# A change to a kernel

A Trainium2 kernel in Tile for eight cores. Each change is traced through the code before it is run; then its result is given, and at the end why.

## The inputs

From the reference program:

~~~python
kernel_name = 'mk_sandwich_d1_jaxref_r8_bd52fb'
_drawn_inputs = setup_float32
def setup_float32(seed: int=0):
    np.random.seed(seed)
    _w = jnp.asarray
    def _L0_attn_setup():
        import jax, jax.numpy as jnp
        import numpy as np
        B, S, E, H = (2, 256, 256, 16)
        NOPE, ROPE, VD = (128, 64, 128)
        QH = NOPE + ROPE
        LORA = 64
        ROPE_THETA = 10000.0
        EPS = 1e-06
        def _rope(xp, cos, sin):
            d2 = xp.shape[-1] // 2
            x1, x2 = (xp[..., :d2], xp[..., d2:])
            return jnp.concatenate([x1 * cos - x2 * sin, x2 * cos + x1 * sin], axis=-1)
        key = jax.random.key(0)
        ks = jax.random.split(key, 5)
        sd = lambda n: 1.0 / np.sqrt(n)
        return {'x': jax.random.normal(ks[0], (B, S, E), jnp.float32), 'wq': jax.random.normal(ks[1], (E, H * QH), jnp.float32) * sd(E), 'wkv_a': jax.random.normal(ks[2], (E, LORA + ROPE), jnp.float32) * sd(E), 'wkv_b': jax.random.normal(ks[3], (LORA, H * (NOPE + VD)), jnp.float32) * sd(LORA), 'wo': jax.random.normal(ks[4], (H * VD, E), jnp.float32) * sd(H * VD), 'kv_norm_scale': jnp.ones((LORA,), jnp.float32)}
    _L0_attn_in = _L0_attn_setup()
    def _L0_ffn_setup():
        import jax, jax.numpy as jnp
        import numpy as np
        B, S, H = (1, 128, 256)
        F = 128
        E = 16
        K = 2
        NS = 1
        ROUTE_SCALE = 1.0
        key = jax.random.key(0)
        ks = jax.random.split(key, 8)
        def w(k, shape, fan_in):
            return jax.random.normal(k, shape, jnp.float32) * fan_in ** (-0.5)
        return {'hidden_states': jax.random.normal(ks[0], (B, S, H), jnp.float32), 'gate_w': w(ks[1], (H, E), H), 'expert_bias': jnp.zeros((E,), jnp.float32), 'shared_gate_w': w(ks[2], (H, F * NS), H), 'shared_up_w': w(ks[3], (H, F * NS), H), 'shared_down_w': w(ks[4], (F * NS, H), F * NS), 'experts_gate_up': w(ks[5], (E, H, 2 * F), H), 'experts_down': w(ks[6], (E, F, H), F)}
    _L0_ffn_in = _L0_ffn_setup()
    _d = {'L0_attn_x': _L0_attn_in['x'], 'L0_attn_wq': _L0_attn_in['wq'], 'L0_attn_wkv_a': _L0_attn_in['wkv_a'], 'L0_attn_wkv_b': _L0_attn_in['wkv_b'], 'L0_attn_wo': _L0_attn_in['wo'], 'L0_attn_kv_norm_scale': _L0_attn_in['kv_norm_scale'], 'L0_ffn_gate_w': _L0_ffn_in['gate_w'], 'L0_ffn_expert_bias': _L0_ffn_in['expert_bias'], 'L0_ffn_shared_gate_w': _L0_ffn_in['shared_gate_w'], 'L0_ffn_shared_up_w': _L0_ffn_in['shared_up_w'], 'L0_ffn_shared_down_w': _L0_ffn_in['shared_down_w'], 'L0_ffn_experts_gate_up': _L0_ffn_in['experts_gate_up'], 'L0_ffn_experts_down': _L0_ffn_in['experts_down']}
    _x0 = _d['L0_attn_x']
    _d['L0_attn_x'] = jax.random.normal(jax.random.fold_in(jax.random.key(0), 1), (1, 2048, 256), dtype=_x0.dtype)
    del _x0
    return _d
def setup_float32(seed=0):
    import zlib
    import numpy as np
    out = dict(_drawn_inputs(seed))
    spreads = {'L0_attn_kv_norm_scale': (1.0, 0.2), 'L0_ffn_expert_bias': (0.0, 0.1)}
    factors = {}
    for name, (base, spread) in spreads.items():
        noise = np.random.default_rng([zlib.crc32(name.encode()), seed]).standard_normal(out[name].shape)
        drawn = base * np.exp(spread * noise) if base else spread * noise
        out[name] = jnp.asarray(drawn.astype(out[name].dtype))
    for name, factor in factors.items():
        out[name] = (out[name] * factor).astype(out[name].dtype)
    return out
def setup_inputs():
    return {k: jnp.asarray(v).astype(jnp.bfloat16) for k, v in setup_float32(0).items()}
~~~

## The kernel

This version passes the check below.

~~~python
import numpy as np
from concourse import mybir, bass
BF = mybir.dt.bfloat16
FH = mybir.dt.float16
F32 = mybir.dt.float32
U32 = mybir.dt.uint32
AF = mybir.ActivationFunctionType
ALU = mybir.AluOpType
CORES = ("core_a", "core_b", "hbm")
GROUPS = [list(range(8))]
SCALE = 192.0 ** -0.5
LIMIT = 60.0
def input_shard_spec():
    return {
        "L0_attn_wkv_b": (None, CORES),
        "L0_attn_wo": (CORES, None),
    }
def _tables():
    inv = 1.0 / 10000.0 ** (np.arange(0, 64, 2) / 64.0)
    qc = np.zeros((8, 128, 2, 256), np.float32)
    kc = np.zeros((8, 128, 2, 2, 64), np.float32)
    mk = np.zeros((8, 128, 16), np.float32)
    for c in range(8):
        tok = 8 * np.arange(256) + c
        ang = tok[:, None] * inv[None]
        cos = np.cos(ang)
        sin = np.sin(ang)
        cc = np.concatenate([cos, cos], 1)
        ss = np.concatenate([-sin, sin], 1)
        qc[c, :, 0] = np.concatenate([cc.T, cc.T], 0)
        qc[c, :, 1] = np.concatenate([ss.T, ss.T], 0)
        kc[c, :, 0] = cc.reshape(2, 128, 64).transpose(1, 0, 2)
        kc[c, :, 1] = ss.reshape(2, 128, 64).transpose(1, 0, 2)
        R, r = np.divmod(np.arange(128), 16)
        mk[c] = (8 * r + R)[:, None] <= (8 * np.arange(16) + c)[None]
    return qc, kc, mk
def kernel(tc, ins, outs):
    nc = tc.nc
    x = ins["L0_attn_x"][0]
    wq, wkva, wkvb, wo = ins["L0_attn_wq"], ins["L0_attn_wkv_a"], ins["L0_attn_wkv_b"], ins["L0_attn_wo"]
    out = outs[0][0]
    qc, kc, mk = _tables()
    d_qc = nc.inline_tensor(qc.astype(np.float16), name="c_qc")
    d_kc = nc.inline_tensor(kc.astype(np.float16), name="c_kc")
    d_mk = nc.inline_tensor(mk.astype(np.float16), name="c_mk")
    d_id = nc.inline_tensor(np.eye(128).astype(np.float16), name="c_id")
    d_cb = nc.dram_tensor("d_cb", [16, 128], FH)
    pid = nc.sync.partition_id()
    ET = mybir.EngineType
    with tc.sbuf_pool(name="w", bufs=1) as wp, tc.sbuf_pool(name="work", bufs=2) as kp, \
            tc.manual_schedule(engines={ET.PE, ET.DVE, ET.Activation, ET.Pool}):
        p1 = tc.psum_pool(name="ps", bufs=2)
        pp = p1.__enter__()
        p0 = tc.psum_pool(name="ps0", bufs=4)
        pq0 = p0.__enter__()
        wa = wp.tile([128, 2, 192], BF, name="wa")
        nc.scalar.dma_start(out=wa[:, :, 0:128], in_=wkva.rearrange("(c p) n -> p c n", p=128))
        ident = wp.tile([128, 128], FH, name="ident")
        nc.scalar.dma_start(out=ident[:], in_=d_id[:, :])
        wbo = wp.tile([64, 512], BF, name="wbo")
        nc.scalar.dma_start(out=wbo[:], in_=wkvb[:, :])
        kvs = wp.tile([128, 64], BF, name="kvs")
        nc.scalar.dma_start(out=kvs[:], in_=ins["L0_attn_kv_norm_scale"][:].partition_broadcast(128))
        xo = wp.tile([128, 2, 256], BF, name="xo")
        nc.sync.dma_start(out=xo[:], in_=x.rearrange("(t p c) e -> c p t e", c=8, t=2)[bass.ds(pid, 1)].rearrange("o p t e -> (o p) t e"))
        wqo = wp.tile([128, 2, 384], BF, name="wqo")
        nc.sync.dma_start(out=wqo[:], in_=wq.rearrange("(c p) n -> p c n", p=128)[:, :, bass.ds(pid * 384, 384)])
        wpe = wp.tile([128, 2, 2, 16, 64], BF, name="wpe")
        wqv = wq.rearrange("(c p) (h d) -> p c h d", p=128, d=192)
        nc.sync.dma_start(out=wpe[:, 0, 0], in_=wqv[:, 0, :, 128:192])
        tk = wp.tile([128, 2, 2, 64], FH, name="tk")
        nc.sync.dma_start(out=tk[:], in_=d_kc[bass.ds(pid, 1)].rearrange("o p a t d -> (o p) a t d"))
        nc.sync.dma_start(out=wpe[:, 1, 0], in_=wqv[:, 1, :, 128:192])
        tq = wp.tile([128, 2, 256], FH, name="tq")
        nc.sync.dma_start(out=tq[:], in_=d_qc[bass.ds(pid, 1)].rearrange("o p a t -> (o p) a t"))
        msk = wp.tile([128, 16], FH, name="msk")
        nc.sync.dma_start(out=msk[:], in_=d_mk[bass.ds(pid, 1)].rearrange("o p a -> (o p) a"))
        woo = wp.tile([128, 2, 256], BF, name="woo")
        nc.sync.dma_start(out=woo[:], in_=wo.rearrange("(h p) e -> p h e", p=128))
        V = wp.tile([128, 16, 65], FH, name="V")
        norms = wp.tile([128, 2], F32, name="norms")
        allnorms = wp.tile([128, 8, 2], F32, name="allnorms")
        sq = wp.tile([128, 32, 128], BF, name="sq")
        nq = wp.tile([128, 8], F32, name="nq")
        nc.gpsimd.memset(V[:, :, 64:65], 1.0)
        ones = wp.tile([128, 2], BF, name="ones")
        nc.gpsimd.memset(ones[:], 1.0)
        warm = wp.tile([128, 512], FH, name="warm")
        nc.vector.memset(warm[:], 0.0)
        pre = wp.tile([128, 1], F32, name="pre")
        nc.scalar.activation(pre[:], warm[:, 0:1], AF.Sqrt)
        epsb = wp.tile([128, 2], F32, name="epsb")
        nc.gpsimd.memset(epsb[:, 0:1], 1e-5)
        nc.gpsimd.memset(epsb[:, 1:2], 1e-6)
        lnn = [0]
        lnst = []
        for k in range(6):
            st = wp.tile([128, 9], F32, name=f"lnst{k}")
            nc.gpsimd.memset(st[:, 6:8], 0.0)
            nc.gpsimd.memset(st[:, 8:9], 256e-5)
            lnst.append(st)
        mhalf = wp.tile([128, 2], F32, name="mhalf")
        nc.gpsimd.memset(mhalf[:], -0.5)
        gw = wp.tile([128, 2, 16], BF, name="gw")
        eb = wp.tile([128, 16], BF, name="eb")
        eb2 = wp.tile([128, 16], F32, name="eb2")
        sgu = wp.tile([128, 2, 256], BF, name="sgu")
        egu = wp.tile([128, 16, 2, 256], BF, name="egu")
        edn = wp.tile([128, 17, 256], BF, name="edn")
        edc = wp.tile([128, 17, 256], FH, name="edc")
        edm = wp.tile([128, 17], F32, name="edm")
        def late_loads(after):
            def ld(out, in_):
                i = nc.sync.dma_start(out=out, in_=in_)
                tc.add_manual_dep(i.ins, after.ins.name, mybir.DependencyInfo(mybir.DependencyClass.Sync, mybir.DependencyReason.DATA), reason="load after the exchanges")
            ld(gw[:], ins["L0_ffn_gate_w"].rearrange("(c p) n -> p c n", p=128))
            ld(eb[:], ins["L0_ffn_expert_bias"][:].partition_broadcast(128))
            ld(sgu[:, :, 0:128], ins["L0_ffn_shared_gate_w"].rearrange("(c p) n -> p c n", p=128))
            ld(sgu[:, :, 128:256], ins["L0_ffn_shared_up_w"].rearrange("(c p) n -> p c n", p=128))
            ld(edn[:, 16], ins["L0_ffn_shared_down_w"][:, :])
            egv = ins["L0_ffn_experts_gate_up"].rearrange("e (c p) n -> p e c n", p=128)
            edv = ins["L0_ffn_experts_down"].rearrange("e p n -> p e n")
            for q in range(4):
                ld(egu[:, 4 * q:4 * q + 4], egv[:, 4 * q:4 * q + 4])
                ld(edn[:, 4 * q:4 * q + 4], edv[:, 4 * q:4 * q + 4])
        def bank(dt=F32, n=512):
            return pp.tile([128, n], dt, tag="m", name="m")
        def bank0(dt=F32, n=512):
            return pq0.tile([128, n], dt, tag="b", name="b")
        def ybank(b, dt=F32, n=512):
            return pp.tile([128, n], dt, tag=f"a{b}", name=f"a{b}", bufs=1)
        def pair(dt=F32, tag="S"):
            return pS.tile([128, 2, 512 if dt is F32 else 1024], dt, tag=tag, name=tag)
        WL = wp.tile([128, 8, 256], FH, name="WL")
        KT = wp.tile([128, 8, 256], FH, name="KT")
        WVO = wp.tile([128, 8, 256], FH, name="WVO")
        every = [wp.tile([128, 8, 256], BF, name=f"every{t}") for t in range(2)]
        def send(cc, i, dst, src):
            cc.remote_dma_broadcast_einops(dst, src, remote_sem=cc.sems[i], repeat="R p f -> S p R f")
            cc.wait_inc(cc.sems[i], 16, acquire=[dst])
        c0 = tc.collective(replica_groups=GROUPS, shared_outs=[WL[:], KT[:], WVO[:]], sems=3)
        cc0 = c0.__enter__()
        def idle(n, wps):
            for _ in range(n):
                nc.tensor.matmul(wps[:], warm[:, 0:128], warm[:], start=True, stop=True)
        idle(10, bank())
        identb = wp.tile([128, 128], BF, name="identb")
        nc.vector.tensor_copy(identb[:], ident[:])
        pW = ybank(0, BF, 1024)
        pWv = pW[:, 0:512].rearrange("p (h c k) -> p h c k", h=2, c=2)
        pW2 = ybank(1, BF, 1024)
        for k in range(4):
            nc.tensor.transpose(pW2[:, 64 * k:64 * k + 64], wbo[:, 128 * k:128 * k + 128], identb[0:64, 0:64])
        for h in range(2):
            for c in range(2):
                nc.tensor.transpose(pWv[:, h, c], wqo[:, c, 192 * h:192 * h + 128], identb[:])
        xn = wp.tile([128, 2, 256], FH, name="xn")
        mv0 = wp.tile([128, 2, 2], F32, name="mv0")
        rs0 = wp.tile([128, 2], F32, name="rs0")
        for t in range(2):
            st = kp.tile([128, 6], F32, tag="st", name="st", bufs=4)
            nc.vector.bn_stats(st[:], xo[:, t])
            nc.vector.bn_aggr(mv0[:, t], st[:])
            nc.scalar.activation(rs0[:, t:t + 1], mv0[:, t, 1:2], AF.Sqrt, bias=epsb[:, 0:1])
        wbT = wp.tile([128, 4, 64], BF, name="wbT")
        pT = [bank0(FH, 1024)[:, 0:256].rearrange("p (c k) -> p c k", c=2) for _ in range(2)]
        xnT = wp.tile([128, 2, 256], FH, name="xnT")
        wqT = wp.tile([128, 2, 2, 128], BF, name="wqT")
        nc.scalar.copy(wqT[:].rearrange("p h c k -> p (h c k)"), pW[:, 0:512])
        nc.scalar.copy(wbT[:].rearrange("p a k -> p (a k)"), pW2[:, 0:256])
        nc.gpsimd.tensor_copy(wa[:, :, 128:160], wa[:, :, 96:128])
        nc.gpsimd.tensor_copy(wa[:, :, 160:192], wa[:, :, 64:96])
        def swap(c):
            nc.gpsimd.tensor_copy(wpe[:, c, 1, :, 0:32], wpe[:, c, 0, :, 32:64])
            nc.gpsimd.tensor_copy(wpe[:, c, 1, :, 32:64], wpe[:, c, 0, :, 0:32])
        swap(0)
        for t in range(2):
            nc.vector.reciprocal(rs0[:, t:t + 1], rs0[:, t:t + 1])
            nc.vector.tensor_scalar(xn[:, t], xo[:, t], mv0[:, t, 0:1], rs0[:, t:t + 1], ALU.subtract, ALU.mult)
            for c in range(2):
                nc.tensor.transpose(pT[t][:, c], xn[:, t, 128 * c:128 * c + 128], ident[:])
        pK = [bank0()[:, 0:192] for _ in range(2)]
        pF = bank()
        pFv = pF[:, 0:256].rearrange("p (c h l) -> p c h l", c=2, h=2)
        for t in range(2):
            nc.vector.tensor_copy(xnT[:, :, 128 * t:128 * t + 128], pT[t])
            for c in range(2):
                nc.tensor.matmul(pK[t], xnT[:, c, 128 * t:128 * t + 128], wa[:, c], start=(c == 0), stop=(c == 1))
            if t == 0:
                for c in range(2):
                    for h in range(2):
                        nc.tensor.matmul(pFv[:, c, h], wqT[:, h, c], wbT[:, 2 * h], start=True, stop=True)
        ms = wp.tile([128, 2], F32, name="ms")
        junk = wp.tile([128, 2, 64], F32, name="junk")
        rk = wp.tile([128, 2], F32, name="rk")
        Kd = wp.tile([128, 2, 128], FH, name="Kd")
        kt1 = wp.tile([128, 2, 64], F32, name="kt1")
        kt2 = wp.tile([128, 2, 64], F32, name="kt2")
        myWL = wp.tile([128, 256], FH, name="myWL")
        for t in range(2):
            nc.scalar.activation(junk[:, t], pK[t][:, 0:64], AF.Square, accum_out=ms[:, t:t + 1])
            nc.vector.tensor_tensor(kt1[:, t], pK[t][:, 64:128], tk[:, 0, t], ALU.mult)
            nc.vector.tensor_tensor(kt2[:, t], pK[t][:, 128:192], tk[:, 1, t], ALU.mult)
        nc.scalar.copy(myWL[:], pF[:, 0:256])
        WLv = WL[:].rearrange("p r (c l) -> p r c l", c=2)
        send(cc0, 0, WL[:], myWL[:])
        nc.scalar.activation(rk[:], ms[:], AF.Sqrt, bias=epsb[:, 1:2], scale=1.0 / 64)
        nc.scalar.activation(pre[:], ms[:, 0:1], AF.Exp, scale=0.0)
        nc.vector.reciprocal(rk[:], rk[:])
        for t in range(2):
            nc.vector.scalar_tensor_tensor(Kd[:, t, 0:64], pK[t][:, 0:64], rk[:, t:t + 1], kvs[:], ALU.mult, ALU.mult)
        nc.vector.tensor_tensor(Kd[:, :, 64:128], kt1[:], kt2[:], ALU.add)
        swap(1)
        QT = wp.tile([128, 16, 2, 8, 16], FH, name="QT")
        def rope_mm(t, b4, a):
            ps = bank() if t else bank0()
            for q in range(4):
                hp = 4 * b4 + q
                for c in range(2):
                    nc.tensor.matmul(ps[:, 128 * q:128 * q + 128], wpe[:, c, a, 2 * hp:2 * hp + 2].rearrange("p h d -> p (h d)"),
                                     xnT[:, c, 128 * t:128 * t + 128], start=(c == 0), stop=(c == 1))
            return ps
        def rope_mul(t, a, src):
            tx = kp.tile([128, 4, 128], FH, tag=f"t{a}", name=f"t{a}")
            nc.vector.tensor_tensor(tx[:], src.rearrange("p (q j) -> p q j", q=4),
                                    tq[:, a, 128 * t:128 * t + 128].unsqueeze(1).to_broadcast([128, 4, 128]), ALU.mult)
            return tx
        def rope_add(t, b4, tt, hh, eng, g0=0, gs=8):
            v = [z[64 * hh:64 * hh + 64].rearrange("p q (g r) -> p q g r", g=8)[:, :, g0:g0 + gs] for z in tt]
            eng.tensor_tensor(QT[64:128, 8 * t + g0:8 * t + g0 + gs, hh, 4 * b4:4 * b4 + 4, :].rearrange("p g q r -> p q g r"), v[0], v[1], ALU.add)
        def lat_mm(t, b4):
            ps = bank() if t else ybank(b4)
            for q in range(4):
                hp = 4 * b4 + q
                for c in range(2):
                    nc.tensor.matmul(ps[:, 128 * q:128 * q + 128], WLv[:, hp, c], xnT[:, c, 128 * t:128 * t + 128], start=(c == 0), stop=(c == 1))
            return ps
        def lat_out(t, b4, ps, hh, copy, gs=8, g0=0):
            copy(QT[0:64, 8 * t + g0:8 * t + g0 + gs, hh, 4 * b4:4 * b4 + 4, :].rearrange("p g q r -> p q g r"),
                 ps[64 * hh:64 * hh + 64].rearrange("p (q g r) -> p q g r", q=4, g=8)[:, :, g0:g0 + gs])
        pa0 = rope_mm(0, 0, 0)
        pKT = bank0(FH, 1024)
        for t in range(2):
            nc.tensor.transpose(pKT[:, 128 * t:128 * t + 128], Kd[:, t], ident[:])
        myK = wp.tile([128, 256], FH, name="myK")
        nc.vector.tensor_copy(myK[:], pKT[:, 0:256])
        send(cc0, 1, KT[:], myK[:])
        pb0 = rope_mm(0, 0, 1)
        tt = [rope_mul(0, 0, pa0[:]), rope_mul(0, 1, pb0[:])]
        rope_add(0, 0, tt, 1, nc.gpsimd)
        rope_add(0, 0, tt, 0, nc.vector)
        tt = []
        for a in range(2):
            pz = rope_mm(0, 1, a)
            hold = pb0
            raw = kp.tile([128, 512], FH, tag="raw", name="raw")
            nc.scalar.copy(raw[:], pz[:])
            tt.append(rope_mul(0, a, raw[:]))
        tt01 = tt
        for hh in range(2):
            rope_add(0, 1, tt01, hh, nc.vector, 0, 4)
        pl = [lat_mm(0, 0), lat_mm(0, 1)]
        for b4 in range(2):
            for hh in range(2):
                lat_out(0, b4, pl[b4], hh, nc.scalar.copy, 4, 0)
        KB = wp.tile([128, 16, 128], FH, name="KB")
        def kcopy(s):
            return nc.vector.tensor_copy(KB[:, 4 * s:4 * s + 4].rearrange("p g (r j) -> p g r j", r=8),
                                         KT[:].rearrange("p r (g j) -> p g r j", g=16)[:, 4 * s:4 * s + 4])
        for b4 in range(2):
            for hh in range(2):
                lat_out(0, b4, pl[b4], hh, nc.scalar.copy, 4, 4)
        pV = bank()
        for h in range(2):
            nc.tensor.matmul(pV[64 * h:64 * h + 64, 0:256], wbT[:, 2 * h + 1], woo[:, h], start=True, stop=True, tile_position=(0, 64 * h))
        pr0 = rope_mm(1, 0, 0)
        nc.tensor.matmul(hold[:, 0:128], warm[0:64, 0:128], QT[0:64, 3, 0].rearrange("p q r -> p (q r)"), start=True, stop=True)
        kcopy(0)
        for hh in range(2):
            rope_add(0, 1, tt01, hh, nc.vector, 4, 4)
        myVO = wp.tile([128, 256], FH, name="myVO")
        stv = kp.tile([128, 6], F32, tag="st", name="st", bufs=4)
        nc.vector.bn_stats(stv[:], pV[:, 0:256])
        mvv = kp.tile([128, 2], F32, tag="mv", name="mv", bufs=4)
        nc.vector.bn_aggr(mvv[:], stv[:])
        nc.vector.tensor_scalar(myVO[:], pV[:, 0:256], mvv[:, 0:1], None, ALU.subtract)
        kc_ = kcopy(1)
        send(cc0, 2, WVO[:], myVO[:])
        c0.__exit__(None, None, None)
        late_loads(kc_)
        p0.__exit__(None, None, None)
        p2 = tc.psum_pool(name="pS", bufs=2, reuse_waits="tile")
        pS = p2.__enter__()
        def vmake():
            for s in range(4):
                pVt = bank(FH, 1024)
                for kb in range(4):
                    nc.tensor.transpose(pVt[:, 64 * kb:64 * kb + 64], KB[0:64, 4 * s + kb], ident[0:64, 0:64])
                nc.vector.tensor_copy(V[:, 4 * s:4 * s + 4, 0:64], pVt[:, 0:256].rearrange("p (k d) -> p k d", k=4))
                yield
        xoc = wp.tile([128, 2, 256], F32, name="xoc")
        OT = wp.tile([128, 8, 16, 16], FH, name="OT")
        def full(s, kb):
            return [(s, kb, 4 * s, 4 * s + 4, 0)]
        def tri(s):
            d = 4 * s
            return full(s, d), [(s, d + 3, d + 3, d + 4, 0), (s, d + 1, d + 1, d + 2, 256), (s, d + 1, d + 2, d + 4, 512)]
        tiles = []
        SGF = [0]
        for s in range(4):
            F = [full(s, kb) for kb in range(4 * s)]
            A, B = tri(s)
            C = [(z, 4 * z + 2, g, g + 1, 256 * (z - s) + 512 * (g % 2)) for g_ in (2, 3) for z in (s, s + 1) for g in (4 * z + g_,)]
            tiles += [[A, B, C], F[:1] + [A] + F[1:2] + [B] + F[2:], F[:1] + [A] + F[1:2] + [B] + F[2:3] + [C] + F[3:], F[:1] + [A] + F[1:2] + [B] + F[2:]][s]
            SGF.append(len(tiles))
        accs = {}
        Ps = {}
        later = []
        def s_step(i):
            S = pair()
            Sf = S[:].rearrange("p a b -> p (a b)")
            for s, kb, g0, g1, col in tiles[i]:
                for g in range(g0, g1, 2):
                    w = 256 * min(2, g1 - g)
                    nc.tensor.matmul(Sf[:, col:col + w], KB[:, kb],
                                     QT[:, g:g + w // 256].rearrange("p g x q r -> p (g x q r)"), start=True, stop=True)
                    col += w
            P = kp.tile([128, 1024], BF, tag="P", name="P", bufs=6)
            nc.scalar.activation(P[:], Sf[:], AF.Exp, scale=SCALE)
            Ps[i] = P
        def mask(i):
            m = 256 * sum(kb == g0 for s, kb, g0, g1, col in tiles[i])
            if m:
                pd = Ps[i][:, 0:m].rearrange("p (q r) -> p q r", r=16)
                nc.vector.tensor_tensor(pd, pd, msk[:].unsqueeze(1).to_broadcast([128, m // 16, 16]), ALU.mult)
        def av_step(i):
            s = next(z for z in range(4) if i < SGF[z + 1])
            first, last = i == SGF[s], i == SGF[s + 1] - 1
            if first:
                accs[s] = [ybank(b) for b in range(2)]
            P = Ps.pop(i)
            chunks = [(P, z, kb, g, hx, col + 256 * (g - g0) + 128 * hx) for z, kb, g0, g1, col in tiles[i] for g in range(g0, g1) for hx in range(2)]
            if not first:
                chunks.sort(key=lambda z: z[2] == z[3])
            if first:
                chunks += later
                later.clear()
            seen = set()
            for P, z, kb, g, hx, col in chunks:
                if z != s:
                    later.append((P, z, kb, g, hx, col))
                    continue
                b, o = (g - 4 * s) // 2, ((g % 2) * 2 + hx) * 65
                nc.tensor.matmul(accs[s][b][:, o:o + 65], P[:, col:col + 128], V[:, kb],
                                 start=(first and b not in seen), stop=last, skip_group_check=True)
                seen.add(b)
        Os = {}
        def norm(s):
            recs = []
            for b in range(2):
                av = accs[s][b][:, 0:260].rearrange("p (q c) -> p q c", c=65)
                rec = kp.tile([128, 4, 1], F32, tag="rec", name="rec")
                nc.vector.reciprocal(rec[:], av[:, :, 64:65])
                recs.append((av, rec))
            O = Os[s] = kp.tile([128, 4, 128], FH, tag="O", name="O")
            for b, (av, rec) in enumerate(recs):
                nc.vector.tensor_tensor(O[:, 2 * b:2 * b + 2].rearrange("p a (h l) -> p (a h) l", h=2), av[:, :, 0:64], rec[:].to_broadcast([128, 4, 64]), ALU.mult)
        def zbank(dt=F32, n=512):
            return pS.tile([128, n], dt, tag="z", name="z", bufs=4)
        def otr(s, pool=None):
            O = Os.pop(s)
            pO = zbank(FH, 1024) if s == 3 and pool is None else bank(FH, 1024)
            for gi in range(4):
                nc.tensor.transpose(pO[:, 128 * gi:128 * gi + 128], O[:, gi], ident[:])
            nc.vector.tensor_copy(OT[:, :, 4 * s:4 * s + 4].rearrange("p q g r -> p g q r"),
                                  pO[:, 0:512].rearrange("p (g q r) -> p g q r", g=4, q=8))
        yo = wp.tile([128, 2, 256], BF, name="yo")
        outv = out.rearrange("(t p c) e -> p t c e", t=2, c=8)
        X1, X2T, CB = {}, {}, {}
        def ln_stats(src):
            st = lnst[lnn[0] % 6]
            lnn[0] += 1
            nc.vector.bn_stats(st[:, 0:6], src)
            mv = kp.tile([128, 2], F32, tag="mv", name="mv", bufs=4)
            nc.vector.bn_aggr(mv[:], st[:])
            rs = kp.tile([128, 1], F32, tag="rs", name="rs", bufs=4)
            nc.gpsimd.tensor_tensor(rs[:], mv[:, 1:2], mhalf[:, 0:1], ALU.pow)
            return rs
        def front(t):
            pa = bank()
            for hp in range(8):
                nc.tensor.matmul(pa[:, 0:256], OT[:, hp, 8 * t:8 * t + 8].rearrange("p g r -> p (g r)"), WVO[:, hp], start=(hp == 0), stop=(hp == 7))
                if not t:
                    yield
            rs = ln_stats(pa[:, 0:256])
            yield 0
            x1c = kp.tile([128, 256], FH, tag="x1c", name="x1c")
            nc.vector.scalar_tensor_tensor(x1c[:], pa[:, 0:256], rs[:], xoc[:, t], ALU.mult, ALU.add)
            rs2 = ln_stats(x1c[:])
            yield 1
            dg = kp.tile([128, 128], FH, tag="dg", name="dg")
            nc.vector.tensor_scalar(dg[:], ident[:], rs2[:], None, ALU.mult)
            p2 = bank()
            for c in range(2):
                nc.tensor.matmul(p2[:, 128 * c:128 * c + 128], x1c[:, 128 * c:128 * c + 128], dg[:], start=True, stop=True)
            x2T = X2T[t] = kp.tile([128, 2, 128], FH, tag="x2T", name="x2T")
            nc.vector.tensor_copy(x2T[:].rearrange("p c k -> p (c k)"), p2[:, 0:256])
            yield 2
            pr = bank()
            for c in range(2):
                nc.tensor.matmul(pr[:, 0:16], x2T[:, c], gw[:, c], start=(c == 0), stop=(c == 1))
            sc = kp.tile([128, 16], F32, tag="sc", name="sc")
            nc.scalar.activation(sc[:], pr[:, 0:16], AF.Tanh, scale=0.5)
            yield 3
            bs = kp.tile([128, 16], F32, tag="bs", name="bs")
            nc.vector.tensor_tensor(bs[:], sc[:], eb2[:], ALU.add)
            m8 = kp.tile([128, 8], F32, tag="m8", name="m8")
            nc.vector.max(m8[:], bs[:])
            nc.vector.memset(m8[:, 2:8], 3e38)
            rp = kp.tile([128, 16], F32, tag="rp", name="rp")
            nc.vector.match_replace(out=rp[:], in_to_replace=m8[:], in_values=bs[:], imm_value=-3e38)
            s1 = kp.tile([128, 16], F32, tag="s1", name="s1")
            nc.gpsimd.tensor_scalar(s1[:], sc[:], 1.0, 0.5, ALU.add, ALU.mult)
            yield 4
            dn = kp.tile([128, 1], F32, tag="dn", name="dn")
            cs = kp.tile([128, 16], F32, tag="cs", name="cs")
            nc.vector.scalar_tensor_tensor(cs[:], rp[:], -1e38, s1[:], ALU.is_lt, ALU.mult, accum_out=dn[:])
            nc.vector.tensor_scalar(dn[:], dn[:], 1e-20, None, ALU.add)
            cb = CB[t] = kp.tile([128, 16], FH, tag="cb", name="cb")
            nc.vector.reciprocal(dn[:], dn[:])
            nc.vector.tensor_scalar(cb[:], cs[:], dn[:], None, ALU.mult)
            x1 = X1[t] = kp.tile([128, 256], F32, tag="x1", name="x1")
            nc.vector.tensor_scalar(x1[:], x1c[:], mv0[:, t, 0:1], None, ALU.add)
            yield 5
        def combrows(t, q, eng):
            if q == 0:
                CB[t, 0] = kp.tile([128, 16, 128], FH, tag="cB", name="cB")
            pc = bank()
            for e in range(4):
                nc.tensor.matmul(pc[:, 128 * e:128 * e + 128], CB[t][:, 4 * q + e:4 * q + e + 1].to_broadcast([128, 128]), ident[:], start=True, stop=True)
            dst = CB[t, 0][:, 4 * q:4 * q + 4].rearrange("p e k -> p (e k)")
            (nc.scalar.copy if eng == "act" else nc.vector.tensor_copy)(dst, pc[:])
        def xmm(t, es, a, z=None):
            z = zbank() if z is None else z
            for i, e in enumerate(es):
                for c in range(2):
                    w = egu[:, e, c, 128 * a:128 * a + 128] if e < 16 else sgu[:, c, 128 * a:128 * a + 128]
                    nc.tensor.matmul(z[:, 128 * i:128 * i + 128], w, X2T[t][:, c], start=(c == 0), stop=(c == 1))
            return z
        def gate(t, es, zg=None):
            n = 128 * len(es)
            zg = xmm(t, es, 0) if zg is None else zg
            sg = kp.tile([128, 512], FH, tag="sg", name="sg", bufs=4)
            nc.scalar.activation(sg[:, 0:n], zg[:, 0:n], AF.Silu)
            return t, es, sg
        def mulu(t, es, sg, zu):
            n = 128 * len(es)
            hb = kp.tile([128, 512], FH, tag="hb", name="hb", bufs=4)
            nc.vector.tensor_tensor(hb[:, 0:n], sg[:, 0:n], zu[:, 0:n], ALU.mult)
            return t, es, hb
        def weigh(t, es, hb, eng):
            if es[0] == 16:
                return t, es, hb
            h = kp.tile([128, 512], FH, tag="h", name="h", bufs=6)
            eng.tensor_tensor(h[:], hb[:], CB[t, 0][:, es[0]:es[0] + 4].rearrange("p e k -> p (e k)"), ALU.mult)
            return t, es, h
        def down(py, t, es, h):
            for i, e in enumerate(es):
                nc.tensor.matmul(py[:, 0:256], h[:, 128 * i:128 * i + 128], edc[:, e], start=(e == 16), stop=(e == 15))
        def centre(e0, e1, eng):
            m = edm[:, e0:e1]
            nc.vector.tensor_reduce(m, edn[:, e0:e1], mybir.AxisListType.X, ALU.add)
            nc.vector.tensor_scalar(m, m, 1.0 / 256, None, ALU.mult)
            eng.tensor_tensor(edc[:, e0:e1], edn[:, e0:e1], m.unsqueeze(2).to_broadcast([128, e1 - e0, 256]), ALU.subtract)
        def touch(hb):
            tch = kp.tile([128, 1], FH, tag="tch", name="tch")
            nc.gpsimd.tensor_copy(tch[:], hb[2][:, 0:1])
        def finish(t, py, rs3=None):
            rs3 = ln_stats(py) if rs3 is None else rs3
            nc.vector.scalar_tensor_tensor(yo[:, t], py, rs3[:], X1[t][:], ALU.mult, ALU.add)
            parts = [slice(32 * h, 32 * h + 32) for h in range(4)] if t else [slice(0, 128)]
            for h, r in enumerate(parts):
                send(cc1, t + h, every[t][r], yo[r, t])
            for r in parts:
                nc.sync.dma_start(out=outv[r, t], in_=every[t][r])
        v = vmake()
        G = [[16]] + [[4 * q + e for e in range(4)] for q in range(4)]
        s_step(0)
        s_step(1)
        next(v)
        r1 = [rope_mul(1, 0, pr0[:])]
        for s in range(2, 4):
            kcopy(s)
        s_step(2)
        mask(0)
        f0 = front(0)
        at0 = {18: 0, 20: 1, 23: 2, 24: 3, 25: 4, 26: 5}
        last = len(tiles) - 1
        def rope1(k):
            a = k % 2
            if a == 0:
                r1.clear()
            r1.append(rope_mul(1, a, rope_mm(1, k // 2, a)[:]))
            if a:
                for hh in range(2):
                    rope_add(1, k // 2, r1, hh, nc.gpsimd if hh and k == 1 else nc.vector)
        def squares(k):
            src = QT[:].rearrange("p g x q r -> p (g x) (q r)")[:, 4 * k:4 * k + 4]
            nc.gpsimd.tensor_tensor(sq[:, 4 * k:4 * k + 4], src, src, ALU.mult)
        def knorms():
            k2 = kp.tile([128, 2, 128], F32, tag="k2", name="k2")
            for t in range(2):
                nc.vector.scalar_tensor_tensor(k2[:, t], Kd[:, t], 1.0, Kd[:, t], ALU.mult, ALU.mult, accum_out=nq[:, 4 + t:5 + t])
            nc.vector.tensor_reduce(norms[:, 1:2], nq[:, 4:6], mybir.AxisListType.X, ALU.max)
        def qnorms(k):
            pn = bank()
            for j in range(8):
                nc.tensor.matmul(pn[:, j:j + 1], sq[:, 8 * k + j], ones[:, 0:1], start=True, stop=True)
            nc.vector.tensor_reduce(nq[:, k:k + 1], pn[:, 0:8], mybir.AxisListType.X, ALU.max)
        def bound():
            mx = kp.tile([128, 2], BF, tag="mx", name="mx")
            nc.vector.tensor_reduce(mx[:], allnorms[:].rearrange("p r k -> p k r"), mybir.AxisListType.X, ALU.max)
            yield
            pm = bank()
            for k in range(2):
                nc.tensor.matmul(pm[0:1, 128 * k:128 * k + 128], mx[:, k:k + 1], identb[:], start=True, stop=True)
            yield
            m2 = kp.tile([1, 2], F32, tag="m2", name="m2")
            nc.vector.tensor_reduce(m2[:], pm[0:1, 0:256].rearrange("p (k j) -> p k j", k=2), mybir.AxisListType.X, ALU.max)
            nc.vector.tensor_scalar(m2[:, 0:1], m2[:, 0:1], m2[:, 1:2], None, ALU.mult)
            nc.vector.tensor_scalar(safe[:], m2[:, 0:1], (LIMIT / SCALE) ** 2, None, ALU.is_le)
            yield
        safe = wp.tile([1, 1], mybir.dt.int32, name="safe")
        bnd = bound()
        for i in range(len(tiles)):
            if i + 3 <= last:
                s_step(i + 3)
            if i in (2, 7, 12):
                next(v)
            if i < last:
                mask(i + 1)
            av_step(i)
            if i == 14:
                qnorms(3)
            if 14 <= i <= 17:
                next(f0)
                next(f0)
            if i + 1 in SGF:
                norm(SGF.index(i + 1) - 1)
            if i in (0, 2, 3):
                rope1(max(i, 1))
            if i in (0, 1):
                b4 = i
                ps = lat_mm(1, b4)
                for hh in range(2):
                    lat_out(1, b4, ps, hh, nc.scalar.copy)
            if i in (8, 10, 21):
                otr({8: 0, 10: 1, 21: 2}[i])
            if i in (13, 14):
                nc.gpsimd.tensor_scalar(xoc[:, i - 13], xo[:, i - 13], mv0[:, i - 13, 0:1], None, ALU.subtract)
            if i == 13:
                nc.vector.tensor_scalar(eb2[:], eb[:], 2.0, None, ALU.mult)
            if i in at0:
                next(f0)
            if 5 <= i <= 12:
                squares(i - 5)
            if i == 9:
                knorms()
            if i in (9, 11, 13):
                qnorms((i - 9) // 2)
            if i == 15:
                c1 = tc.collective(replica_groups=GROUPS, shared_outs=[allnorms[:], every[0][:], every[1][:]], sems=6)
                cc1 = c1.__enter__()
            if i == 16:
                nc.vector.tensor_reduce(norms[:, 0:1], nq[:, 0:4], mybir.AxisListType.X, ALU.max)
                send(cc1, 5, allnorms[:], norms[:])
            if i == 31:
                z16 = bank()
                xmm(0, G[0], 0, z16[:, 0:128])
                xmm(0, G[0], 1, z16[:, 256:384])
            if i == 32:
                za = xmm(0, G[1], 0, bank())
            if i == 27:
                pc = bank(FH, 1024)
                nc.tensor.transpose(pc[0:16, 0:128], CB[0][:], ident[:])
                cbT = kp.tile([16, 128], FH, tag="cbT", name="cbT")
                nc.vector.tensor_copy(cbT[:], pc[0:16, 0:128])
                nc.sync.dma_start(out=d_cb[:, :], in_=cbT[:])
                CB[0, 0] = kp.tile([128, 16, 128], FH, tag="cB", name="cB")
                nc.sync.dma_start(out=CB[0, 0][:].rearrange("p e k -> p (e k)"), in_=d_cb[:, :].flatten().partition_broadcast(128))
            if i in (27, 28, 29):
                next(bnd)
            if i in (12, 13, 14, 15, 16, 22, 27, 28, 29):
                q = (12, 13, 14, 15, 16, 22, 27, 28, 29).index(i)
                centre(2 * q, min(17, 2 * q + 2), nc.gpsimd)
        p2.__exit__(None, None, None)
        p2 = tc.psum_pool(name="pz", bufs=4, reuse_waits="tile")
        pS = p2.__enter__()
        V_, P_ = nc.vector, nc.gpsimd
        g16, u16 = gate(0, G[0], z16[:, 0:128]), z16[:, 256:384]
        ga = gate(0, G[1], za)
        ua = xmm(0, G[1], 1)
        otr(3)
        gb = gate(0, G[2])
        h16 = mulu(*g16, u16)
        ha = mulu(*ga, ua)
        wa0 = weigh(*ha, P_)
        f1 = front(1)
        next(f1)
        ub = xmm(0, G[2], 1)
        hb_ = mulu(*gb, ub)
        wb0 = weigh(*hb_, P_)
        next(f1)
        py0 = ybank(0)
        down(py0, *h16)
        gc, uc = gate(0, G[3]), xmm(0, G[3], 1)
        down(py0, *wa0)
        hc = mulu(*gc, uc)
        gd, ud = gate(0, G[4]), xmm(0, G[4], 1)
        next(f1)
        wc0 = weigh(*hc, P_)
        down(py0, *wb0)
        hd = mulu(*gd, ud)
        next(f1)
        g1 = [gate(1, G[0])]
        u1 = [xmm(1, G[0], 1)]
        m1 = [mulu(*g1[0], u1[0])]
        g1.append(gate(1, G[1]))
        u1.append(xmm(1, G[1], 1))
        next(f1)
        wd0 = weigh(*hd, P_)
        down(py0, *wc0)
        next(f1)
        g1.append(gate(1, G[2]))
        down(py0, *wd0)
        u1.append(xmm(1, G[2], 1))
        m1.append(mulu(*g1[1], u1[1]))
        combrows(1, 0, "act")
        combrows(1, 1, "act")
        touch(m1[1])
        w1 = [m1[0], weigh(*m1[1], P_)]
        m1.append(mulu(*g1[2], u1[2]))
        rs0_ = ln_stats(py0[:, 0:256])
        g1.append(gate(1, G[3]))
        u1.append(xmm(1, G[3], 1))
        w1.append(weigh(*m1[2], P_))
        combrows(1, 2, "act")
        m1.append(mulu(*g1[3], u1[3]))
        finish(0, py0[:, 0:256], rs0_)
        g1.append(gate(1, G[4]))
        u1.append(xmm(1, G[4], 1))
        combrows(1, 3, "act")
        w1.append(weigh(*m1[3], V_))
        m1.append(mulu(*g1[4], u1[4]))
        py1 = ybank(1)
        for q in range(4):
            down(py1, *w1[q])
        w1.append(weigh(*m1[4], V_))
        down(py1, *w1[4])
        finish(1, py1[:, 0:256])
        c1.__exit__(None, None, None)
        p2.__exit__(None, None, None)
        p1.__exit__(None, None, None)
        ok = nc.values_load(safe[0:1, 0:1], min_val=0, max_val=1)
        with tc.If(ok == 0, preferred_fallthrough_block=True, label="shift"):
            p1 = tc.psum_pool(name="qs", bufs=1)
            pq = p1.__enter__()
            pp = pq
            mq = kp.tile([128, 8, 16], FH, tag="mq", name="mq")
            nc.vector.tensor_copy(mq[:], msk[:].unsqueeze(1).to_broadcast([128, 8, 16]))
            pm = pq.tile([128, 512], F32, tag="m", name="m")
            nc.tensor.matmul(pm[:, 0:128], mq[:].rearrange("p q r -> p (q r)"), ident[:], start=True, stop=True)
            neg = kp.tile([128, 128], F32, tag="neg", name="neg")
            nc.vector.tensor_scalar(neg[:], pm[:, 0:128], 1.0, 1e30, ALU.subtract, ALU.mult)
            KBf = KB[:].rearrange("p k j -> p (k j)")
            for s in range(4):
                O = Os[s] = kp.tile([128, 4, 128], FH, tag="O", name="O")
                for gi in range(4):
                    g = 4 * s + gi
                    n = 128 * g + 128
                    for hx in range(2):
                        S = pq.tile([128, 2048], F32, tag="S", name="S")
                        for k0 in range(0, n, 512):
                            k1 = min(n, k0 + 512)
                            nc.tensor.matmul(S[:, k0:k1], QT[:, g, hx].rearrange("p q r -> p (q r)"), KBf[:, k0:k1], start=True, stop=True)
                        nc.vector.tensor_tensor(S[:, n - 128:n], S[:, n - 128:n], neg[:], ALU.add)
                        nm = kp.tile([128, 1], F32, tag="nm", name="nm")
                        nc.vector.tensor_reduce(nm[:], S[:, 0:n], mybir.AxisListType.X, ALU.max)
                        nc.vector.tensor_scalar(nm[:], nm[:], -SCALE, None, ALU.mult)
                        Pq = kp.tile([128, 2048], BF, tag="Pq", name="Pq")
                        nc.scalar.activation(Pq[:, 0:n], S[:, 0:n], AF.Exp, scale=SCALE, bias=nm[:])
                        PT = kp.tile([128, 16, 128], BF, tag="PT", name="PT")
                        for k0 in range(0, g + 1, 8):
                            k1 = min(g + 1, k0 + 8)
                            pt = pq.tile([128, 1024], BF, tag="T", name="T", bufs=2)
                            for kb in range(k0, k1):
                                nc.tensor.transpose(pt[:, 128 * (kb - k0):128 * (kb - k0) + 128], Pq[:, 128 * kb:128 * kb + 128], identb[:])
                            nc.vector.tensor_copy(PT[:, k0:k1].rearrange("p k q -> p (k q)"), pt[:, 0:128 * (k1 - k0)])
                        acc = pq.tile([128, 512], F32, tag="acc", name="acc")
                        for kb in range(g + 1):
                            nc.tensor.matmul(acc[:, 0:65], PT[:, kb], V[:, kb], start=(kb == 0), stop=(kb == g))
                        rc = kp.tile([128, 1], F32, tag="rc", name="rc")
                        nc.vector.reciprocal(rc[:], acc[:, 64:65])
                        nc.vector.tensor_scalar(O[:, gi, 64 * hx:64 * hx + 64], acc[:, 0:64], rc[:], None, ALU.mult)
                otr(s, pq)
            p1.__exit__(None, None, None)
            p1 = tc.psum_pool(name="ps2", bufs=2)
            pp = p1.__enter__()
            p2 = tc.psum_pool(name="pz2", bufs=4)
            pS = p2.__enter__()
            c1 = tc.collective(replica_groups=GROUPS, shared_outs=[every[0][:], every[1][:]], sems=6)
            cc1 = c1.__enter__()
            for t in range(2):
                for _ in front(t):
                    pass
                for q in range(4):
                    combrows(t, q, "dve")
                py = ybank(t)
                for es in G:
                    g_ = gate(t, es)
                    h_ = mulu(*g_, xmm(t, es, 1))
                    down(py, *weigh(*h_, V_))
                finish(t, py[:, 0:256])
            c1.__exit__(None, None, None)
            p2.__exit__(None, None, None)
            p1.__exit__(None, None, None)
~~~

## The check

Each version is built for the chip and then run in the instruction-level simulator with its race detector on. The run must end, and the outputs must be finite and agree with the reference within bounds. A version can fail by a data race, a semaphore race, a deadlock, NaN or inf, wrong values, a read of memory that it has not written, or a refusal by the build. The simulator fills memory that was never written with NaN and refuses most reads of bytes that still belong to an earlier tile. Tile gives a tile its slot at its first write; tiles of one tag take their slots in the order in which the code first writes them, while other ready work may be reordered; a deadlock over slots is found when the kernel is built.

## Change 1, to the kernel above

~~~diff
--- before.py
+++ after.py
@@ -44,6 +44,7 @@
     d_kc = nc.inline_tensor(kc.astype(np.float16), name="c_kc")
     d_mk = nc.inline_tensor(mk.astype(np.float16), name="c_mk")
     d_id = nc.inline_tensor(np.eye(128).astype(np.float16), name="c_id")
+    d_sel = nc.inline_tensor((np.arange(128)[:, None] % 32 == np.arange(128)[:, None] // 32 * 4 + np.arange(4)[None]).astype(np.float16), name="c_sel")
     d_cb = nc.dram_tensor("d_cb", [16, 128], FH)
     pid = nc.sync.partition_id()
     ET = mybir.EngineType
@@ -104,6 +105,7 @@
         gw = wp.tile([128, 2, 16], BF, name="gw")
         eb = wp.tile([128, 16], BF, name="eb")
         eb2 = wp.tile([128, 16], F32, name="eb2")
+        sel = wp.tile([128, 4], FH, name="sel")
         sgu = wp.tile([128, 2, 256], BF, name="sgu")
         egu = wp.tile([128, 16, 2, 256], BF, name="egu")
         edn = wp.tile([128, 17, 256], BF, name="edn")
@@ -123,6 +125,7 @@
             for q in range(4):
                 ld(egu[:, 4 * q:4 * q + 4], egv[:, 4 * q:4 * q + 4])
                 ld(edn[:, 4 * q:4 * q + 4], edv[:, 4 * q:4 * q + 4])
+            ld(sel[:], d_sel[:, :])
         def bank(dt=F32, n=512):
             return pp.tile([128, n], dt, tag="m", name="m")
         def bank0(dt=F32, n=512):
@@ -440,6 +443,21 @@
                 nc.tensor.matmul(pc[:, 128 * e:128 * e + 128], CB[t][:, 4 * q + e:4 * q + e + 1].to_broadcast([128, 128]), ident[:], start=True, stop=True)
             dst = CB[t, 0][:, 4 * q:4 * q + 4].rearrange("p e k -> p (e k)")
             (nc.scalar.copy if eng == "act" else nc.vector.tensor_copy)(dst, pc[:])
+        def combT(t):
+            ps = bank()
+            nc.tensor.matmul(ps[:, 0:128], CB[t][:].unsqueeze(1).to_broadcast([128, 8, 16]), ident[:], start=True, stop=True)
+            cT = kp.tile([128, 128], FH, tag="cT", name="cT")
+            nc.scalar.copy(cT[:], ps[:, 0:128])
+            CB[t, 0] = kp.tile([128, 16, 128], FH, tag="cB", name="cB")
+            return cT
+        def combspread(cT, banks):
+            for e in range(4):
+                for q in range(4):
+                    r = slice(32 * q, 32 * q + 32)
+                    nc.tensor.matmul(banks[q][:, 128 * e:128 * e + 128], sel[r, e:e + 1].to_broadcast([32, 128]), cT[r],
+                                     start=True, stop=True, tile_position=(32 * q, 0))
+        def combcopy(t, q, pc):
+            nc.scalar.copy(CB[t, 0][:, 4 * q:4 * q + 4].rearrange("p e k -> p (e k)"), pc[:])
         def xmm(t, es, a, z=None):
             z = zbank() if z is None else z
             for i, e in enumerate(es):
@@ -633,10 +651,13 @@
         next(f1)
         g1.append(gate(1, G[2]))
         down(py0, *wd0)
+        cT = combT(1)
         u1.append(xmm(1, G[2], 1))
         m1.append(mulu(*g1[1], u1[1]))
-        combrows(1, 0, "act")
-        combrows(1, 1, "act")
+        cbk = [ybank(1), zbank(), bank(), bank()]
+        combspread(cT, cbk)
+        combcopy(1, 0, cbk[0])
+        combcopy(1, 1, cbk[1])
         touch(m1[1])
         w1 = [m1[0], weigh(*m1[1], P_)]
         m1.append(mulu(*g1[2], u1[2]))
@@ -644,12 +665,12 @@
         g1.append(gate(1, G[3]))
         u1.append(xmm(1, G[3], 1))
         w1.append(weigh(*m1[2], P_))
-        combrows(1, 2, "act")
+        combcopy(1, 2, cbk[2])
         m1.append(mulu(*g1[3], u1[3]))
         finish(0, py0[:, 0:256], rs0_)
         g1.append(gate(1, G[4]))
         u1.append(xmm(1, G[4], 1))
-        combrows(1, 3, "act")
+        combcopy(1, 3, cbk[3])
         w1.append(weigh(*m1[3], V_))
         m1.append(mulu(*g1[4], u1[4]))
         py1 = ybank(1)
~~~

### Trace

1. The diff, hunk by hunk.
 - `d_sel`: new inline DRAM constant, [128, 4], fp16.
 - `sel`: new SBUF tile in `wp`, [128, 4] FH, 8 bytes a partition.
 - `late_loads`: one more `ld`, `sel[:]` from `d_sel[:, :]`, last in the list, on nc.sync.
 - New `combT` (bank tag "m", kp tag "cT", kp tag "cB"), `combspread` (four PSUM banks, row-tiled matmuls), `combcopy` (ScalarE copy to `CB[t, 0]`).
 - Tail: `cT = combT(1)` after `down(py0, *wd0)`; `cbk = [ybank(1), zbank(), bank(), bank()]`, the spread, copies 0 and 1; copies 2 and 3 replace the later `combrows`.

2. Values of `sel`. The expression is `p % 32 == p // 32 * 4 + e`. For p = 32q + j it is 1 where j = 4q + e. For q = 0, e = 0..3: rows 0..3. For q = 3: j = 12..15, rows 108..111. Shapes [128,1] against [128,1] + [1,4] give [128,4]. The constant is right if `cT` row 32q + 4q + e holds expert 4q + e.

3. Values of `cT`. The stationary operand is `CB[t][:].unsqueeze(1).to_broadcast([128, 8, 16])`, a [K=128, M=128] pattern with steps 0 and 1. Column m = 16a + b reads CB[:, b]. The matmul is lhsT.T @ ident, so ps[m, k] = CB[k, m % 16]. Row 32q + j holds expert j % 16; for j = 4q + e ≤ 15 that is expert 4q + e. Row 108 = 96 + 12 holds expert 12. This agrees with step 2. Is a 3-D stationary pattern with no flattening legal? Elsewhere a 3-D operand is flattened with rearrange, but the old `combrows` uses a 2-D broadcast. The partition is dim 0 and later dims are element steps, which the Trainium skill's SBUF page describes as the operand encoding. Eight by sixteen makes 128 columns; out is [128, 128]. Whether the builder insists on a 2-D lhsT is not printed; `xpos`-style 3-D operands to matmul do not appear, yet a zero step is accepted in the moving and stationary positions of other lines.

4. Correction to step 3: only a stationary zero step is shown (`CB[t][:, 4 * q + e:...].to_broadcast([128, 128])`). The 3-D shape stays a small risk rather than a closed item.

5. Spread values. For each q, `sel[r, e:e+1].to_broadcast([32, 128])` is K=32, M=128; moving `cT[r]` is [32, 128]. Output banks[q][m, 128e + k] = sum over j of sel[32q+j, e] · cT[32q+j, k] = CB[k, 4q+e]. All 128 partitions m get it, as `combrows` gave. fp16 times 1 into fp32, copied to fp16: exact. Values agree.

6. Tile position. `tile_position=(32 * q, 0)`: rows at the operands' start partition 32q, and column 0 as the output starts at partition 0. Size 32 rows by 128 columns is inferred or implied by shapes. q = 3 starts at partition 96. The skill page on TensorE lists 0/32/64/96 for row positions, so it is legal. The passing call `tile_position=(0, 64 * h)` has the same form for columns.

7. Row tiles into one bank. The hazard is two unordered TensorE writes from different row tiles of one tiling mode into one bank × quadrant. Here q selects both row tile and bank: row tile 0 writes banks[0] only, 32 writes banks[1], 64 banks[2], 96 banks[3]. Each bank therefore sees one row tile during the spread. Is the spread adjacent to a full-array write into the same bank? The previous content of banks[q] came from 128-row matmuls, whose readers on ACT or DVE must have finished before the slot is given; the tile release orders that. Later writers of the bank come after `combcopy`. No collision between row tiles follows.

8. Start flags. Every spread matmul has start=True, stop=True, four into one bank at disjoint columns 0, 128, 256, 384. Clearing bits does not clear data, and nothing accumulates. Closed by `start=True, stop=True`.

9. Slots of the pools. `pp` is "ps", bufs=2: tag m two banks, a0 and a1 one each, four banks. `pz` has tag z with bufs=4, four banks. Total 8; no new tag in PSUM.

10. Tag m. Writes in order at the tail: `front(1)` uses pa, p2, pr via `bank()`; then combT's ps; then cbk[2], cbk[3]. Where does f1 stand? `next(f1)` calls: after wa0's f1 creation one (t = 1 does not yield in the loop, so it goes to yield 0), then 1, 2, 3, 4, 5. Six nexts: after f1 made, after wb0, before wc0, after hd, before wd0, after `down(py0, *wc0)`. CB[1] is set by yield 5, before combT. Thus `pr` is the last front bank and read by the Tanh. ps takes the next slot, cbk[2] the one after, cbk[3] reuses ps's slot... with two slots: pr in A, ps in B (p2's), cbk[2] in A after tanh, cbk[3] in B after the copy to cT. The cT copy precedes the spread by data. No later `bank()` in the tail until the shift branch, so holding both until combcopy 2 and 3 blocks nobody. `otr(3)` uses `bank` only if not s == 3; it uses zbank.

11. Tag a1. cbk[0] = ybank(1), bufs=1. The earlier holder is accs[3][1], last read by `norm(3)`. Then py1 = ybank(1) comes after combcopy(1, 0) in code; released on ACT's copy. py1's first write is `down(py1, *w1[0])`, later in PE order. No cycle: the copy waits for spread only.

12. Tag z, four slots. First-write order around the insertion: gate G[2] z, u1 G[2] z (before cbk), then cbk[1], then G[3] gate and up, then G[4]. Number the z tiles from the pz start: ua 1, otr pO 2, gb 3, ub 4, gc 5, uc 6, gd 7, ud 8, g1[0] 9, u1[0] 10, g1[1] 11, u1[1] 12, g1[2] 13, u1[2] 14, cbk[1] 15, g1[3] 16, u1[3] 17, g1[4] 18, u1[4] 19.
 - 15 needs 11's slot: gate G[1] Silu on ACT, issued earlier. Fine.
 - 16 needs 12: read by `m1.append(mulu(*g1[1], u1[1]))` on DVE, before the insertion.
 - 17 needs 13: Silu of g1[2], earlier.
 - 18 needs 14: `mulu(*g1[2], u1[2])`, after touch, on DVE. Its inputs g1[2] and u1[2] were written. It precedes `rs0_` on DVE.
 - 19 needs 15: `combcopy(1, 1)` on ACT, before g1[3]'s Silu. Fine.
 Reuse need not be in strict rotation, but each earlier reader precedes in its own engine order, so no cycle.

13. Manual order on ACT. The engine order is code order. combT's copy sits after gate G[2] Silu; it needs PE's ps, issued on PE after `down(py0, *wd0)`. That needs wd0 from Pool, from hd on DVE; DVE's earlier work does not wait on ACT's combT copy. PE's spread waits on cT; before it on PE are u1[2] matmuls, needing slot 10's mulu, done. No loop.

14. SBUF slots. "cT" has bufs 2, one use. "cB": CB[0,0] at i == 27, CB[1,0] second, two bufs; the shift branch goes on using `combrows`. kp growth: cT 2 × 256 B; `wp` growth: sel 8 B (padded to 32 B). Growth is small. Does `CB[1, 0]`, written only by combcopy, cover reads? weigh for G[1] reads experts 0..3 after copy 0, G[2] reads 4..7 after copy 1, G[3] after copy 2, G[4] after copy 3. Order in code: `weigh(*m1[3], V_)` comes after combcopy 2 and 3. Good.

15. `sel` availability. It is loaded in late_loads, Sync-dependent on kcopy(1). The read is in `combspread`, tens of steps later; Tile tracks the RAW wait. `sel` is read at tail only. The DMA is [128, 4] fp16, 8 B rows, legal on HWDGE.

16. Weights. Four spread row tiles per e, `sel[r, e:e+1]` broadcast with zero step on K=32 partitions starting at 32q; moving starts at the same 32q. Both match the row tile. PE row tiles run concurrently into four different banks; a bank is separate RAM, so no collision. The readers, `combcopy` on ACT, wait for the last write into each bank. The last write of bank 0 is e=3, q=0; matmuls complete in program order.

17. Weighing. Values, slots, banks and orders close. The riskiest access is the concurrent row-tiled write into `banks[q]`, closed by one bank per row position. What remains is the 3-D stationary pattern of `combT`, a possible build refusal, minor. The forecast is a pass.

Verdict before the run: it passes the check (chance of passing: 83 in 100).

### Result

The version was refused by the build.

~~~text
AssertionError: matmul: the stationary operand (lhsT) lowers to [[16, 128], [0, 8], [1, 16]], which must be a [K, M] pattern with exactly one free dimension (got 3 dims including the partition dim); slice or rearrange lhsT so its free dims merge (the compiler back end: "RHS AP can only have one free dimension")
~~~

## Trying a fix

Steps 3, 4 and 17 left this open. [[16, 128], [0, 8], [1, 16]] is `CB[t][:].unsqueeze(1).to_broadcast([128, 8, 16])`: row step 16 on 128 partitions, then two free dimensions, steps 0 and 1, which cannot merge. A tile of 128 consecutive values, as `mq` is in the shift branch, supplies one.

~~~diff
--- before.py
+++ after.py
@@ -446,5 +446,7 @@
         def combT(t):
             ps = bank()
-            nc.tensor.matmul(ps[:, 0:128], CB[t][:].unsqueeze(1).to_broadcast([128, 8, 16]), ident[:], start=True, stop=True)
+            cr = kp.tile([128, 8, 16], FH, tag="cr", name="cr")
+            nc.vector.tensor_copy(cr[:], CB[t][:].unsqueeze(1).to_broadcast([128, 8, 16]))
+            nc.tensor.matmul(ps[:, 0:128], cr[:].rearrange("p q r -> p (q r)"), ident[:], start=True, stop=True)
             cT = kp.tile([128, 128], FH, tag="cT", name="cT")
             nc.scalar.copy(cT[:], ps[:, 0:128])
~~~

The copy and the flattened operand have the form of the `mq` lines, so the stationary pattern has one free dimension. VectorE makes `CB[1]` just before, so the copy adds no cycle of waits. The tag `cr` adds 512 bytes a partition, and PSUM is unchanged. The values of `cT` stay the same. What remains is a second fault behind the refusal, in the row-tiled matmuls of `combspread`, whose `sel` slices start at partitions up to 96; each bank sees one row tile. Chance of passing: 86 in 100.

The patched version passed the check.

The run confirms that a materialised [128, 8, 16] copy, flattened to one free dimension, removes the refusal, and that the row-tiled spread behind it passes the check; the patched version was not run on a chip. The patch cures the fault for the check. It gives up only the broadcast read in place: `combT` now waits for one more VectorE copy and holds an extra tile.

## Why change 1 failed

Two free dimensions of count above 1 merge only where the outer step equals the inner step times the inner count, here 1 × 16 = 16. A step of 0 fails that, and the build's message sets the limit for lhsT. Before the change, `combrows` met it by broadcasting a single column, which leaves one free dimension of step 0 and count 128.

On a chip. The build refuses this version, so no program exists and nothing reaches a chip.

The trace in hindsight. Step 3 asked the right question, "Is a 3-D stationary pattern with no flattening legal?". It leaned on the SBUF page's general operand encoding, but a pattern that this encoding can hold need not be one that the build takes as lhsT. Step 4 reopened the item, but step 17 ranked it "a possible build refusal, minor" and forecast a pass.

The printed code hinted at the limit. `rope_mm` flattens its stationary slice with `rearrange("p h d -> p (h d)")`, and the shift branch does the same for `mq`. For the broadcast view in `combT`, no rearrange alone could have helped; for one matmul to take all 128 columns, the repeated values had to exist in memory, as they do in the patched version.

One smaller slip: step 3 says that a zero step is accepted in the moving position too, which no printed matmul shows; step 4 rightly narrows this to the stationary operand. Step 10 holds: `pa`, `p2` and `pr` alternate over the two tag "m" slots, so `ps` takes the slot that `p2` had. Steps 2 and 5 to 7, on the selector values and one bank per row tile, agree with the code.

To carry over. When a change feeds a broadcast view to a matmul as lhsT, write out its [step, count] pairs and check that the free dimensions merge into one; a step-0 dimension over a stepped one does not merge.
